# A change to a kernel

A Trainium2 kernel in raw Bass. Each change is traced through the code before it is run; then its result is given, and at the end why.

## The inputs

From the reference program:

~~~python
kernel_name = 'mk_adaln_d1_jaxref_r8_1b7f66'
_drawn_inputs = setup_inputs
def setup_inputs(seed: int=0):
    np.random.seed(seed)
    _w = jnp.asarray
    def _L0_attn_setup():
        import jax, jax.numpy as jnp
        import numpy as np
        B, T, C = (2, 256, 128)
        DIM, H = (128, 16)
        HD = DIM // H
        key = jax.random.key(seed)
        ks = jax.random.split(key, 6)
        s_in = 1.0 / np.sqrt(C)
        s_proj = 1.0 / np.sqrt(DIM)
        return {'x': jax.random.normal(ks[0], (B, T, C), dtype=jnp.float32), 'Wqkv': jax.random.normal(ks[1], (C, 3 * DIM), dtype=jnp.float32) * s_in, 'bqkv': jnp.zeros((3 * DIM,), dtype=jnp.float32), 'r_sigma': jnp.float32(0.1), 'Wproj': jax.random.normal(ks[2], (DIM, C), dtype=jnp.float32) * s_proj, 'bproj': jnp.zeros((C,), dtype=jnp.float32)}
    _L0_attn_in = _L0_attn_setup()
    def _L0_ffn_setup():
        import jax, jax.numpy as jnp
        import numpy as np
        B, T, D_IN, D_OUT = (4, 256, 128, 128)
        N_EXPERTS, N_ACTIVE = (8, 2)
        key = jax.random.key(seed)
        k1, k2, k3, k4, k5 = jax.random.split(key, 5)
        s_in = 1.0 / np.sqrt(D_IN)
        x = jax.random.normal(k1, (B, T, D_IN), dtype=jnp.float32)
        w_router = jax.random.uniform(k2, (N_EXPERTS, D_IN), jnp.float32, -s_in, s_in)
        b_router = jax.random.uniform(k3, (N_EXPERTS,), jnp.float32, -s_in, s_in)
        w_experts = jax.random.uniform(k4, (N_EXPERTS, D_OUT, D_IN), jnp.float32, -s_in, s_in)
        b_experts = jax.random.uniform(k5, (N_EXPERTS, D_OUT), jnp.float32, -s_in, s_in)
        return {'x': x, 'w_router': w_router, 'b_router': b_router, 'w_experts': w_experts, 'b_experts': b_experts}
    _L0_ffn_in = _L0_ffn_setup()
    _L0_c = _w((lambda *s: np.random.randn(*s).astype(np.float32) * 0.05)(16, 128))
    _L0_wmod = _w((lambda *s: np.random.randn(*s).astype(np.float32) * 0.05)(128, 6 * 128) * 128 ** (-0.5))
    _d = {'L0_attn_x': _L0_attn_in['x'], 'L0_attn_Wqkv': _L0_attn_in['Wqkv'], 'L0_attn_bqkv': _L0_attn_in['bqkv'], 'L0_attn_r_sigma': _L0_attn_in['r_sigma'], 'L0_attn_Wproj': _L0_attn_in['Wproj'], 'L0_attn_bproj': _L0_attn_in['bproj'], 'L0_ffn_w_router': _L0_ffn_in['w_router'], 'L0_ffn_b_router': _L0_ffn_in['b_router'], 'L0_ffn_w_experts': _L0_ffn_in['w_experts'], 'L0_ffn_b_experts': _L0_ffn_in['b_experts'], 'L0_c': _L0_c, 'L0_wmod': _L0_wmod}
    _x0 = _d['L0_attn_x']
    _d['L0_attn_x'] = jax.random.normal(jax.random.fold_in(jax.random.key(seed), 1), (16, 256, 128), dtype=_x0.dtype)
    del _x0
    return _d
def setup_inputs(seed=0):
    import zlib
    import numpy as np
    out = dict(_drawn_inputs(seed))
    spreads = {'L0_attn_bqkv': (0.0, 0.1), 'L0_attn_bproj': (0.0, 0.614)}
    factors = {'L0_ffn_b_experts': 8.0}
    for name, (base, spread) in spreads.items():
        noise = np.random.default_rng([zlib.crc32(name.encode()), seed]).standard_normal(out[name].shape)
        drawn = base * np.exp(spread * noise) if base else spread * noise
        out[name] = jnp.asarray(drawn.astype(out[name].dtype))
    for name, factor in factors.items():
        out[name] = (out[name] * factor).astype(out[name].dtype)
    return out
~~~

## The kernel

This version passes the check below. Parts that the changes do not touch are left out, as marked.

~~~python
from contextlib import ExitStack
import concourse.bass as bass
from concourse import mybir
F32 = mybir.dt.float32
F32R = mybir.dt.float32r
U32 = mybir.dt.uint32
ALU = mybir.AluOpType
ACT = mybir.ActivationFunctionType
AX = mybir.AxisListType
LN_EPS = 1e-5
GATE_MIN = 0.25
def adaln_block(nc, x, w_qkv, b_qkv, sigma, w_proj, b_proj, w_router, b_router, w_experts, b_experts, cond, w_mod, out):
    NB, T, C = x.shape
    P = 128
    NT = T // P
    NE = w_router.shape[0]
    HD = 8
    H = C // HD
    R = 4
    G = H // R
    ROWS = P // R
    VH = 40
    NC = 4
    EC = NE // NC
    STEPS = NE * NT
    NQKV = 3 * C
    NN = 2 * R * 2 * G
    xv = x.rearrange("b (p t) c -> b p (t c)", t=NT)
    ov = out.rearrange("b (p t) c -> b p (t c)", t=NT)
    rb_dram = nc.dram_tensor("rb_rows", [NB, 3 * C], F32).ap()
    with ExitStack() as ctx:
        def sb(name, shape, dt=F32):
            return ctx.enter_context(nc.sbuf_tensor(name, shape, dt))
        def sem(name):
            return ctx.enter_context(nc.semaphore(name))
        scores = ctx.enter_context(nc.psum_tensor("scores", [P, R, NT * T], F32))
        att_ps = ctx.enter_context(nc.psum_tensor("att_ps", [P, 512], F32))
        ffn_ps = ctx.enter_context(nc.psum_tensor("ffn_ps", [P, 512], F32))
        mid_ps = ctx.enter_context(nc.psum_tensor("mid_ps", [P, 512], F32))
        qkv_ps = ctx.enter_context(nc.psum_tensor("qkv_ps", [P, 512], F32))
        x_all = sb("x_all", [P, NB, NT * C])
        rb_all = sb("rb_all", [P, NB, 3 * C])
        ident = sb("ident", [P, P])
# ... lines 44 to 60 left out
        be_parts = sb("be_parts", [2 * NE, C], F32R)
# ... lines 62 to 91 left out
        probs = sb("probs", [P, G, R, NT * T])
        o_sb = sb("o_sb", [P, T])
        wg = sb("wg", [P, C])
        x2n = sb("x2n", [P, 2, NT * C])
        h2 = sb("h2", [P, T])
        h2_hi = sb("h2_hi", [P, 2, T], F32R)
        h2_lo = sb("h2_lo", [P, 2, T], F32R)
        logit = sb("logit", [P, NT, NE])
        top = sb("top", [P, NT, NE])
        topi = sb("topi", [P, NT, NE], U32)
        eq = sb("eq", [P, NT, 2, NE])
        mask = sb("mask", [P, 2, NT, 2, NE], F32R)
        mask_t = sb("mask_t", [2 * NE, T], F32R)
        acc = sb("acc", [P, 2, NT, C])
        gated = sb("gated", [P, 2, NT * C])
        prod = sb("prod", [P, NE // 2, NT, C])
        last_bias = sb("last_bias", [P, NT, C])
        ld_c = sem("ld_c")
        ld_mod = sem("ld_mod")
        ld_gate = sem("ld_gate")
        ld_x = sem("ld_x")
        ld_x0 = sem("ld_x0")
        ld_x1 = sem("ld_x1")
        ld_xb = (sem("ld_xb0"), sem("ld_xb1"))
        ld_qkv = sem("ld_qkv")
        ld_bq = sem("ld_bq")
        ld_sig = sem("ld_sig")
        ld_we = sem("ld_we")
        ld_wr = sem("ld_wr")
        ld_br = sem("ld_br")
        ld_be = sem("ld_be")
        ld_bp = sem("ld_bp")
# ... lines 124 to 186 left out
        bn2 = sem("bn2")
        ve2 = sem("ve2")
        rstd2 = sem("rstd2")
# ... lines 190 to 197 left out
        logit_ok = sem("logit_ok")
        top_ok = sem("top_ok")
        topi_ok = sem("topi_ok")
        eq_ok = sem("eq_ok")
        mask_ok = sem("mask_ok")
        m_ps = sem("m_ps")
        m_sb = sem("m_sb")
        b_ps = sem("b_ps")
        acc_init = sem("acc_init")
        f_ps = sem("f_ps")
        acc_step = sem("acc_step")
        gated_ok = sem("gated_ok")
        res_ok = sem("res_ok")
        prod_ok = sem("prod_ok")
        sum_ok = sem("sum_ok")
        bias_sb_ok = sem("bias_sb_ok")
        bias_res = sem("bias_res")
        last_gated = sem("last_gated")
        def has(b):
            return 0 <= b < NB
        def f_bank(b, c):
            if b <= NB - 4:
                return (qkv_ps, ffn_ps, att_ps if b < NB - 4 else qkv_ps, ffn_ps)[c][:, :]
            if b == NB - 3:
                return (qkv_ps, ffn_ps)[c % 2][:, :]
            if b == NB - 2:
                return (qkv_ps[:, :], scores[:, 0, :], scores[:, 1, :], scores[:, 3, :])[c]
            return (ffn_ps[:, :], att_ps[:, :], qkv_ps[:, :], scores[:, 0, :])[c]
        def x_bank(b):
            return qkv_ps[:, 0:T] if b < 2 else mid_ps[:, T:2 * T]
        def v_bank(b):
            return qkv_ps if b > 0 else ffn_ps
        def p_bank(b):
            return mid_ps if b < NB - 1 else scores[:, 2, :]
        def b_bank(b):
            return mid_ps[:, 0:NT * C] if b < NB - 1 else scores[:, 2, 0:NT * C]
        def norm_tile(b):
            return (slice(0, NN), slice(0, T)) if b == 0 else (slice(0, P), slice(0, P))
        def stacked(b):
            return 16 * (7 * (b // 2 + 1) - (2 if b % 2 == 0 else 0))
        def steps(b, n):
            return STEPS * b + n - (STEPS // 2 if b == NB - 1 else 0)
        hl_f = hl[:, :, :].bitcast(F32)
# ... lines 241 to 244 left out
        def _(sp):
            sp.dma_start(c_sb[:, :], cond).then_inc(ld_c, 16)
            sp.dma_start(w_mod_sb[:, 0:2 * C], w_mod[:, 0:2 * C]).then_inc(ld_mod, 16)
            sp.dma_start(bq_all[:, :], b_qkv.partition_broadcast(P)).then_inc(ld_bq, 16)
            sp.dma_start(x_all[:, 1, :], xv[1]).then_inc(ld_x0, 16)
            sp.dma_start(w_mod_sb[:, 2 * C:6 * C], w_mod[:, 2 * C:6 * C]).then_inc(ld_gate, 16)
            sp.dma_start(sig[:, 0:1], sigma.partition_broadcast(1)).then_inc(ld_sig, 16)
# ... lines 252 to 276 left out
                                     np_f[(2 * t + 1) * ROWS:(2 * t + 2) * ROWS, 0:P]).then_inc(done, 16)
            def step(k):
                if has(k + 1):
                    stack(k + 1)
                if k == -1:
                    sp.dma_start(x_all[:, 2:4, :], xv[2:4].rearrange("b p n -> p b n")).then_inc(ld_x1, 16)
                    sp.wait_ge(gates_ok, 2)
                    sp.dma_start(rb_dram, rb16[:, :]).then_inc(st_rb, 16)
                    sp.wait_ge(st_rb, 16)
                    sp.dma_start(rb_all[:, 0, :], rb_dram[0].partition_broadcast(P)).then_inc(ld_rb[0], 16)
                if has(k) and has(k + 1):
                    sp.dma_start(rb_all[:, k + 1, :], rb_dram[k + 1].partition_broadcast(P)).then_inc(ld_rb[(k + 1) % 2], 16)
                if k >= 0 and has(k + 4):
                    sp.dma_start(x_all[:, k + 4, :], xv[k + 4]).then_inc(ld_xb[k % 2], 16)
                if has(k - 3):
                    sp.wait_ge(res_ok, k - 2)
                    sp.dma_start(ov[k - 3], x_all[:, k - 3, :]).then_inc(stored, 16)
            for k in range(-1, NB + 3):
                step(k)
            sp.wait_ge(stored, 16 * NB)
        @block.gpsimd
        def _(pool):
            nc.gpsimd.memset(ident[:, :], 0.0).then_inc(ident_z, 1)
            pool.wait_ge(ident_z, 1)
            nc.gpsimd.affine_select(out=ident[:, :], in_=ident[:, :], compare_op=ALU.not_equal, fill=1.0, base=0,
                                    pattern=[[-1, P]], channel_multiplier=1).then_inc(ident_ok, 1)
            nc.gpsimd.memset(expo[:, :], -0.5).then_inc(expo_ok, 1)
            nc.gpsimd.memset(eps[:, :], LN_EPS * C).then_inc(expo_ok, 1)
            nc.gpsimd.iota(slot_e[:, :, :, :], [[0, NT], [0, 2], [1, NE]], base=0, channel_multiplier=0,
                           allow_small_or_imprecise_dtypes=True).then_inc(slot_ok, 1)
            pool.wait_ge(expo_ok, 2)
            pool.wait_ge(cols_ok, 1)
            def preset(par, half):
                nc.gpsimd.tensor_copy(st[:, par, :, half * T:(half + 1) * T],
                                      ones_col[:, half:half + 1].unsqueeze(1).broadcast_to([P, G, T])).then_inc(st_ok[par], 1)
            def rsqrt(n, b, par, bn, ve_ok, rstd_ok):
                pool.wait_ge(bn, b + 1)
                nc.gpsimd.tensor_tensor(ve[:, n, :], stats[:, n, par, 2:6:3], eps[:, :], ALU.add).then_inc(ve_ok, 1)
                pool.wait_ge(ve_ok, b + 1)
                nc.gpsimd.tensor_tensor(rstd[:, n, :], ve[:, n, :], expo[:, :], ALU.pow).then_inc(rstd_ok, 1)
            def normalise(b, par):
                pool.wait_ge(rstd1, b + 1)
                for t in range(NT):
                    i = nc.gpsimd.tensor_scalar(xn[:, par, t * C:(t + 1) * C], x_all[:, b, t * C:(t + 1) * C],
                                                stats[:, 0, par, 3 * t + 1:3 * t + 2], rstd[:, 0, t:t + 1], ALU.subtract, ALU.mult)
                i.then_inc(xn_ok, 1)
            def gate(b):
                par = b % 2
                pool.wait_ge(acc_step, STEPS * (b + 1))
                nc.gpsimd.tensor_tensor(gated[:, par, :].rearrange("p (t c) -> p t c", t=NT), acc[:, par, :, :],
                                        rb_all[:, b, 2 * C:3 * C].unsqueeze(1).broadcast_to([P, NT, C]), ALU.mult).then_inc(gated_ok, 1)
                pool.wait_ge(gated_ok, b + 1)
                nc.gpsimd.tensor_tensor(x_all[:, b, :], x_all[:, b, :], gated[:, par, :], ALU.add).then_inc(res_ok, 1)
            def weigh(k):
                par = k % 2
                pool.wait_ge(ld_rb[par], 16 * (k // 2 + 1))
                if k == 0:
                    pool.wait_ge(ld_proj, 16)
                else:
                    pool.wait_ge(proj_ps, k)
                nc.gpsimd.tensor_tensor(wg[:, :], wproj_sb[:, :], rb_all[:, k, 0:C], ALU.mult).then_inc(wg_ok, 1)
                xs = x_all[:, k, :].rearrange("p (t c) -> p t c", t=NT)
                nc.gpsimd.tensor_tensor(xs, xs, rb_all[:, k, C:2 * C].unsqueeze(1).broadcast_to([P, NT, C]), ALU.add).then_inc(xp_ok, 1)
            def step(k):
                par = k % 2
                if k < 0:
                    rsqrt(0, k + 2, par, bn1, ve1, rstd1)
                    if k == -2:
                        preset(0, 1)
                    if k == -1:
                        normalise(k + 2, par)
                        preset(1, 0)
                        preset(1, 1)
                        nc.gpsimd.memset(vpad[:, 1, :, :, :].rearrange("p t h w -> p (t h w)"), 0.0).then_inc(vpad1_ok, 1)
                if has(k + 1) and k >= 0:
                    pool.wait_ge(qkf_ok, k + 2)
                    nc.gpsimd.tensor_tensor(sq[:, :, :], qkf[:, :, :], qkf[:, :, :], ALU.mult).then_inc(sq_ok, 1)
                    pool.wait_ge(hi_ok, k + 2)
                    nc.gpsimd.tensor_tensor(hl[:, 1:4:2, :], qkf[:, :, :], hl_f[:, 0:4:2, :], ALU.subtract).then_inc(lo_ok, 1)
                if has(k - 1):
                    rsqrt(1, k - 1, (k + 1) % 2, bn2, ve2, rstd2)
                if has(k + 2) and k >= 0:
                    rsqrt(0, k + 2, par, bn1, ve1, rstd1)
                    normalise(k + 2, par)
                if has(k - 3):
                    gate(k - 3)
                if has(k):
                    weigh(k)
            def tail():
                b = NB - 1
                gate(b - 2)
                rsqrt(1, b, b % 2, bn2, ve2, rstd2)
                pool.wait_ge(h2_hi_ok, NB)
                nc.gpsimd.tensor_tensor(h2_lo[:, b % 2, :], h2[:, :], h2_hi[:, b % 2, :].bitcast(F32), ALU.subtract).then_inc(h2_parts, 1)
                q = (b - 1) % 2
                pool.wait_ge(acc_step, steps(b - 1, STEPS // 2))
                wide = gated[:, q, :].rearrange("p (t c) -> p t c", t=NT)
                for e in range(NE // 2):
                    pool.wait_ge(prod_ok, e + 1)
                    if e > 0:
                        pool.wait_ge(sum_ok, e)
                    nc.gpsimd.tensor_tensor(wide, wide if e > 0 else acc[:, q, :, :], prod[:, e, :, :], ALU.add).then_inc(sum_ok, 1)
                pool.wait_ge(sum_ok, NE // 2)
                nc.gpsimd.tensor_tensor(wide, wide, rb_all[:, b - 1, 2 * C:3 * C].unsqueeze(1).broadcast_to([P, NT, C]), ALU.mult).then_inc(gated_ok, 1)
                pool.wait_ge(gated_ok, b)
                nc.gpsimd.tensor_tensor(x_all[:, b - 1, :], x_all[:, b - 1, :], gated[:, q, :], ALU.add).then_inc(res_ok, 1)
                pool.wait_ge(bias_sb_ok, 1)
                nc.gpsimd.tensor_tensor(gated[:, b % 2, :].rearrange("p (t c) -> p t c", t=NT), last_bias[:, :, :],
                                        rb_all[:, b, 2 * C:3 * C].unsqueeze(1).broadcast_to([P, NT, C]), ALU.mult).then_inc(gated_ok, 1)
                pool.wait_ge(gated_ok, b + 1)
                nc.gpsimd.tensor_tensor(x_all[:, b, :], x_all[:, b, :], gated[:, b % 2, :], ALU.add).then_inc(bias_res, 1)
            preset(0, 0)
            for k in range(-2, NB):
                step(k)
            tail()
        @block.scalar
        def _(act):
            two_sigma = nc.alloc_register(mybir.EngineType.Activation, "two_sigma")
            nc.scalar.dma_start(x_all[:, 0, :], xv[0]).then_inc(ld_x, 16)
            nc.scalar.dma_start(wqkv_sb[:, :], w_qkv).then_inc(ld_qkv, 16)
            nc.scalar.preload_act_table(ACT.Exp)
            act.wait_ge(ct_ps, 1)
            nc.scalar.activation(silu_t[:, 0, :], ffn_ps[:, 0:NB], ACT.Exp, scale=-1.0).then_inc(c_exp, 1)
            def weights():
                act.wait_ge(ld_qkv, 16)
                for a in range(2):
                    i = nc.scalar.copy(wqk_sb[:, a, :].rearrange("p (r d g) -> p r d g", r=R, d=HD),
                                       wqkv_sb[:, a * C:(a + 1) * C].rearrange("p (r g d) -> p r d g", r=R, g=G))
                i.then_inc(wqk_ok, 1)
            def high_parts():
                act.wait_ge(qkf_ok, 1)
                nc.scalar.copy(hl[:, 0:4:2, :], qkf[:, :, :]).then_inc(hi_ok, 1)
            def norm_high(b):
                act.wait_ge(n_ps, b + 1)
                nc.scalar.copy(norm_hi[norm_tile(b)], qkv_ps[norm_tile(b)]).then_inc(nh_ok, 1)
            def first_low_rows():
                act.wait_ge(lo_ok, 1)
                act.wait_ge(st_ok[0], 2)
                nc.scalar.dma_start(st_f[2:P:4, 0, :, :], hl_f[:, 1:3, :]).then_inc(st_in[0], 16)
            def first_norm_rows():
                act.wait_ge(norm_ok, 1)
                nc.scalar.dma_start(st_f[3:P:16, 0, :, 0:T], np_f[0:NN // 2, :]).then_inc(st_in[0], 16)
            def exp(k, g, half):
                n = G * k + g
                act.wait_ge((qk_a, qk_b)[half], n + 1)
                if k > 0:
                    act.wait_ge(pv_done, n - G + 1)
                nc.scalar.activation(probs[:, g, 2 * half:2 * half + 2, :], scores[:, 2 * half:2 * half + 2, :], ACT.Exp,
                                     scale=two_sigma).then_inc((exp_a, exp_b)[half], 1)
            def start_acc(b):
                act.wait_ge(b_ps, b + 1)
                if b >= 2:
                    act.wait_ge(gated_ok, b - 1)
                nc.scalar.copy(acc[:, b % 2, :, :].rearrange("p t c -> p (t c)"), b_bank(b)).then_inc(acc_init, 1)
            def heads_out(b):
                act.wait_ge(pv_done, G * (b + 1))
                nc.scalar.copy(o_sb[:, :], att_ps[:, 0:T]).then_inc(o_ok, 1)
            def second_norm(b):
                act.wait_ge(x2t_ps, b + 1)
                if b > 0:
                    act.wait_ge(h2_parts, b)
                nc.scalar.activation(h2[:, :], mid_ps[:, 0:T], ACT.Identity, bias=shift_col[:, 1, b:b + 1],
                                     scale=scale_col[:, 1, b:b + 1]).then_inc(h2_ok, 1)
            def mask_rows(b):
                act.wait_ge(m_ps, b + 1)
                nc.scalar.copy(mask_t[:, :], mid_ps[0:2 * NE, 0:T]).then_inc(m_sb, 1)
            def step(k):
                if has(k):
                    exp(k, 0, 0)
                    exp(k, 0, 1)
                if has(k - 1):
                    heads_out(k - 1)
                if k == -1:
                    high_parts()
                    act.wait_ge(ld_sig, 16)
                    nc.scalar.mul(sig[:, 1:2], sig[:, 0:1], 2.0).then_inc(sig_ok, 1)
                    first_low_rows()
                    first_norm_rows()
                    act.wait_ge(sig_ok, 1)
                    nc.scalar.reg_load(two_sigma, sig[0:1, 1:2].bitcast(U32))
                    act.wait_ge(ld_be, 32)
                    nc.scalar.copy(be_hi[:, :], be_sb[:, :]).then_inc(be_hi_ok, 1)
                if has(k):
                    exp(k, 1, 0)
                    exp(k, 1, 1)
                if has(k + 1) and k >= 0:
                    norm_high(k + 1)
                if has(k):
                    exp(k, 2, 0)
                    exp(k, 2, 1)
                if has(k - 2):
                    start_acc(k - 2)
                if has(k):
                    exp(k, 3, 0)
                    exp(k, 3, 1)
                if has(k + 2):
                    act.wait_ge(xt_ps, k + 3)
                    if k == -2:
                        act.wait_ge(mod_sb, 2)
                    nc.scalar.activation(h1[:, :], x_bank(k + 2), ACT.Identity, bias=shift_col[:, 0, k + 2:k + 3],
                                         scale=scale_col[:, 0, k + 2:k + 3]).then_inc(h1_ok, 1)
                if has(k - 1):
                    second_norm(k - 1)
            def last():
                b = NB - 1
                exp(b, 0, 0)
                exp(b, 0, 1)
                heads_out(b - 1)
                exp(b, 1, 0)
                exp(b, 1, 1)
                mask_rows(b - 2)
                exp(b, 2, 0)
                start_acc(b - 2)
                exp(b, 2, 1)
                second_norm(b - 1)
                exp(b, 3, 0)
                exp(b, 3, 1)
            def products(b, c):
                act.wait_ge(f_ps, NC * b + c + 1)
                for e in range(EC):
                    for t in range(NT):
                        i = nc.scalar.mul(prod[:, EC * (c - NC // 2) + e, t, :], f_bank(b, c)[:, (t * EC + e) * C:(t * EC + e + 1) * C],
                                          mask[:, b % 2, t, 0, EC * c + e:EC * c + e + 1].bitcast(F32))
                    i.then_inc(prod_ok, 1)
            def tail():
                b = NB - 1
                mask_rows(b - 1)
                heads_out(b)
                start_acc(b - 1)
                products(b - 1, 2)
                second_norm(b)
                act.wait_ge(h2_ok, NB)
                nc.scalar.copy(h2_hi[:, b % 2, :], h2[:, :]).then_inc(h2_hi_ok, 1)
                products(b - 1, 3)
                mask_rows(b)
                act.wait_ge(b_ps, b + 1)
                nc.scalar.copy(last_bias[:, :, :].rearrange("p t c -> p (t c)"), b_bank(b)).then_inc(bias_sb_ok, 1)
            weights()
            for k in range(-2, NB - 1):
                step(k)
            last()
            tail()
        @block.vector
        def _(dve):
            v = nc.vector
            def columns():
                v.tensor_reduce(ones_col[:, 0:1], ident[:, 11:P:16], AX.X, ALU.add)
                v.tensor_reduce(ones_col[:, 1:2], ident[:, 3:P:16], AX.X, ALU.add).then_inc(cols_ok, 1)
            def silu():
                dve.wait_ge(c_exp, 1)
                v.tensor_scalar(silu_t[:, 0, :], silu_t[:, 0, :], 1.0, None, ALU.add).then_inc(c_den, 1)
                dve.wait_ge(c_den, 1)
                v.reciprocal(silu_t[:, 1, :], silu_t[:, 0, :]).then_inc(c_rec, 1)
                dve.wait_ge(c_rec, 1)
                v.tensor_tensor(s_t[:, :], ffn_ps[:, 0:NB], silu_t[:, 1, :], ALU.mult).then_inc(c_silu, 1)
            def modulation(n):
                dve.wait_ge((mod_ps, mod2_ps)[n], 1)
                cols = mid_ps[:, 2 * n * NB:2 * (n + 1) * NB].rearrange("p (m b) -> p m b", m=2)
                done = (mod_sb, mod2_sb)[n]
                v.tensor_copy(shift_col[:, n, :], cols[:, 0, :]).then_inc(done, 1)
                v.tensor_scalar(scale_col[:, n, :], cols[:, 1, :], 1.0, float(C) ** 0.5, ALU.add, ALU.mult).then_inc(done, 1)
            def first_normalise():
                dve.wait_ge(rstd1, 1)
# ... lines 540 to 543 left out
            def first_parts():
                dve.wait_ge(qkf_ok, 1)
                v.tensor_tensor(sq[:, :, :], qkf[:, :, :], qkf[:, :, :], ALU.mult).then_inc(sq_ok, 1)
                dve.wait_ge(hi_ok, 1)
                v.tensor_tensor(hl[:, 1:4:2, :], qkf[:, :, :], hl_f[:, 0:4:2, :], ALU.subtract).then_inc(lo_ok, 1)
            def bias_columns():
# ... lines 550 to 554 left out
                i.then_inc(bq_pick_ok, 1)
                v.tensor_reduce(nw_pick[:, :, :], ident[:, :].rearrange("p (r d g) -> p r g d", r=R, d=HD), AX.X, ALU.add).then_inc(nw_pick_ok, 1)
                dve.wait_ge(bq_pick_ok, 1)
                v.tensor_reduce(bqk_col[:, :], bq_pick[:, :, :], AX.X, ALU.add).then_inc(bqk_ok, 1)
                dve.wait_ge(nw_pick_ok, 1)
                for i in range(2):
                    n = v.tensor_scalar(nw[:, :, i, :], nw_pick[:, :, :], -0.5, None, ALU.mult)
                n.then_inc(nw_ok, 1)
                v.tensor_reduce(lo_col[:, :], ident[:, :].rearrange("p (m i g) -> p i m g", i=2, g=G)[:, 1, :, :], AX.XY, ALU.add, negate=True).then_inc(nw_ok, 1)
                v.tensor_reduce(be_col[:, :], ident[:, NE:2 * NE], AX.X, ALU.add, negate=True).then_inc(nw_ok, 1)
                v.tensor_copy(ident_r[:, :], ident[:, :]).then_inc(ident_r_ok, 1)
            def gate_rows():
                dve.wait_ge(gate_ps, 1)
# ... lines 568 to 570 left out
                dve.wait_ge(g_step, 2)
                v.scalar_tensor_tensor(g_up[:, :, :], gates, 0.0, g_up[:, :, :], ALU.is_ge, ALU.mult).then_inc(g_step, 1)
                v.scalar_tensor_tensor(g_down[:, :, :], gates, 0.0, g_down[:, :, :], ALU.is_lt, ALU.mult).then_inc(g_step, 1)
                dve.wait_ge(g_step, 4)
                dve.wait_ge(ld_bp, 16)
                v.tensor_tensor(rb16[:, 0:C], g_up[:, 0, :], g_down[:, 0, :], ALU.add).then_inc(g_step, 1)
                v.tensor_tensor(rb16[:, 2 * C:3 * C], g_up[:, 1, :], g_down[:, 1, :], ALU.add).then_inc(gates_ok, 1)
                dve.wait_ge(g_step, 5)
                v.tensor_tensor(rb16[:, C:2 * C], rb16[:, 0:C], bp16[:, :], ALU.mult).then_inc(gates_ok, 1)
            def expert_weights(half):
                if half == 0:
# ... lines 582 to 584 left out
                else:
                    v.tensor_copy(we_t[:, 512:2 * 512], mid_ps[:, :]).then_inc(wet_sb, 1)
                    dve.wait_ge(be_hi_ok, 1)
                    dve.wait_ge(nw_ok, 3)
                    v.scalar_tensor_tensor(be_parts[:, :], be_hi[:, :].bitcast(F32), be_col[0:2 * NE, :], be_sb[:, :], ALU.mult, ALU.add).then_inc(be_ok, 1)
            def ln_stats(n, b, par, done):
                v.bn_stats(stats[:, n, par, :], x_all[:, b, :].rearrange("p (t c) -> p c t", t=NT)).then_inc(done, 1)
            def experts(b, c):
                q = b % 2
                bank = f_bank(b, c)
                dve.wait_ge(f_ps, NC * b + c + 1)
                for e in range(EC):
                    for t in range(NT):
                        j = NT * (EC * c + e) + t
                        y = bank[:, (t * EC + e) * C:(t * EC + e + 1) * C]
                        m = mask[:, q, t, 0, EC * c + e:EC * c + e + 1].bitcast(F32)
                        if j < NT and b == NB - 1:
                            dve.wait_ge(gated_ok, b - 1)
                            dve.wait_ge(mask_ok, b + 1)
                            v.tensor_scalar(acc[:, q, t, :], y, m, None, ALU.mult).then_inc(acc_step, 1)
                            continue
                        if j < NT:
                            dve.wait_ge(acc_init, b + 1)
                        else:
                            dve.wait_ge(acc_step, steps(b, j - NT + 1))
                        v.scalar_tensor_tensor(acc[:, q, t, :], y, m, acc[:, q, t, :], ALU.mult, ALU.add).then_inc(acc_step, 1)
# ... lines 611 to 638 left out
            def first_residual(b):
                dve.wait_ge(proj_ps, b + 1)
                dve.wait_ge(xp_ok, b + 1)
                v.tensor_tensor(x_all[:, b, :], p_bank(b)[:, 0:NT * C], x_all[:, b, :], ALU.add).then_inc(x1_ok, 1)
            def second_stats(b):
                dve.wait_ge(x1_ok, b + 1)
                ln_stats(1, b, b % 2, bn2)
            def normalise(b):
                par = b % 2
                dve.wait_ge(rstd2, b + 1)
                for t in range(NT):
                    i = v.tensor_scalar(x2n[:, par, t * C:(t + 1) * C], x_all[:, b, t * C:(t + 1) * C],
                                        stats[:, 1, par, 3 * t + 1:3 * t + 2], rstd[:, 1, t:t + 1], ALU.subtract, ALU.mult)
                i.then_inc(x2n_ok, 1)
            def mask_rows(b):
                dve.wait_ge(m_ps, b + 1)
                v.tensor_copy(mask_t[:, :], mid_ps[0:2 * NE, 0:T]).then_inc(m_sb, 1)
            def split_h2(b):
                par = b % 2
                dve.wait_ge(h2_ok, b + 1)
                v.tensor_copy(h2_hi[:, par, :], h2[:, :]).then_inc(h2_hi_ok, 1)
                dve.wait_ge(h2_hi_ok, b + 1)
                v.tensor_tensor(h2_lo[:, par, :], h2[:, :], h2_hi[:, par, :].bitcast(F32), ALU.subtract).then_inc(h2_parts, 1)
            def choose(b):
                dve.wait_ge(r_ps, b + 1)
                if b == 0:
                    dve.wait_ge(ld_br, 16)
                    dve.wait_ge(slot_ok, 1)
                v.tensor_tensor(logit[:, :, :], mid_ps[:, 0:NT * NE].rearrange("p (t e) -> p t e", t=NT),
                                br_all[:, :].unsqueeze(1).broadcast_to([P, NT, NE]), ALU.add).then_inc(logit_ok, 1)
                dve.wait_ge(logit_ok, b + 1)
                for t in range(NT):
                    i = v.max(top[:, t, :], logit[:, t, :])
                i.then_inc(top_ok, 1)
                dve.wait_ge(top_ok, b + 1)
                for t in range(NT):
                    i = v.max_index(topi[:, t, :], top[:, t, :], logit[:, t, :])
                i.then_inc(topi_ok, 1)
                dve.wait_ge(topi_ok, b + 1)
                v.tensor_tensor(eq[:, :, :, :], slot_e[:, :, :, :], topi[:, :, 0:2].unsqueeze(3).broadcast_to([P, NT, 2, NE]),
                                ALU.is_equal).then_inc(eq_ok, 1)
                dve.wait_ge(eq_ok, b + 1)
                v.tensor_tensor(mask[:, b % 2, :, :, :], eq[:, :, 0:1, :].broadcast_to([P, NT, 2, NE]),
                                eq[:, :, 1:2, :].broadcast_to([P, NT, 2, NE]), ALU.add).then_inc(mask_ok, 1)
            def split_weights():
                dve.wait_ge(wet_sb, 1)
# ... lines 685 to 693 left out
            def step(k):
                if has(k - 3):
                    experts(k - 3, 1)
                if k < 0:
                    first_stats(k + 2)
                if k == -2:
                    silu()
                    first_normalise()
                    modulation(0)
                if k == -1:
                    bias_columns()
                if k == -1:
                    queries_keys(k + 1)
                if k == -1:
                    first_parts()
                    norm_rows(0)
                    values(0)
                    modulation(1)
                    gate_rows()
                    expert_weights(0)
                    queries_keys(1)
                    expert_weights(1)
                    return
                if k == -2:
                    return
                if has(k - 2):
                    choose(k - 2)
                if has(k + 1):
                    if k > 0:
                        queries_keys(k + 1)
                    high_parts(k + 1)
                if has(k - 3):
                    experts(k - 3, 2)
                if has(k - 1):
                    first_residual(k - 1)
                if has(k + 1):
                    norm_rows(k + 1)
                if has(k - 1):
                    second_stats(k - 1)
                if has(k + 2):
                    first_stats(k + 2)
                if has(k - 2):
                    mask_rows(k - 2)
                if has(k - 1):
                    normalise(k - 1)
                if has(k - 2):
                    split_h2(k - 2)
                if has(k + 1):
                    values(k + 1)
                if has(k - 3):
                    experts(k - 3, 3)
                if k == 0:
                    split_weights()
                if has(k - 2):
                    experts(k - 2, 0)
            def last():
                b = NB - 1
                experts(b - 3, 1)
                choose(b - 2)
                split_h2(b - 2)
                first_residual(b - 1)
                second_stats(b - 1)
                experts(b - 3, 2)
                normalise(b - 1)
                experts(b - 3, 3)
                experts(b - 2, 0)
                choose(b - 1)
                split_h2(b - 1)
                experts(b - 2, 1)
                experts(b - 2, 2)
            def tail():
                b = NB - 1
                first_residual(b)
                second_stats(b)
                experts(b - 2, 3)
                normalise(b)
                experts(b - 1, 0)
                choose(b)
                experts(b - 1, 1)
                for c in range(NC):
                    experts(b, c)
                par = b % 2
                dve.wait_ge(acc_step, steps(b, STEPS))
                v.tensor_tensor(acc[:, par, :, :], acc[:, par, :, :], rb_all[:, b, 2 * C:3 * C].unsqueeze(1).broadcast_to([P, NT, C]),
                                ALU.mult).then_inc(last_gated, 1)
                dve.wait_ge(last_gated, 1)
                dve.wait_ge(bias_res, 1)
                v.tensor_tensor(x_all[:, b, :], x_all[:, b, :], acc[:, par, :, :].rearrange("p t c -> p (t c)"), ALU.add).then_inc(res_ok, 1)
            dve.wait_ge(ident_ok, 1)
            columns()
            v.memset(vpad[:, 0, :, :, :].rearrange("p t h w -> p (t h w)"), 0.0).then_inc(vpad_ok, 1)
            for k in range(-2, NB - 1):
                step(k)
            last()
            tail()
        @block.tensor
        def _(pe):
            def warm_up(n):
                for _ in range(n):
                    pe.matmul(scores[:, R - 1, 0:P], ident[:, :], ident[:, :], start=True, stop=True)
            def fill(n):
                pe.wait_ge(wr_sb_ok, 1)
                for _ in range(n):
                    pe.matmul(att_ps[:, 0:P], ident[:, :], ident[:, :], start=True, stop=True)
            def modulation():
                pe.wait_ge(ident_ok, 1)
                warm_up(3)
                pe.wait_ge(ld_c, 16)
                pe.transpose(ffn_ps[:, 0:NB], c_sb[:, :], ident[0:NB, 0:NB]).then_inc(ct_ps, 1)
                warm_up(4)
                pe.wait_ge(c_silu, 1)
                pe.wait_ge(ld_mod, 16)
                for m in range(2):
                    i = pe.matmul(mid_ps[:, m * NB:(m + 1) * NB], w_mod_sb[:, m * C:(m + 1) * C], s_t[:, :], start=True, stop=True)
                i.then_inc(mod_ps, 1)
# ... lines 809 to 817 left out
            def expert_weights():
# ... lines 819 to 822 left out
                for e in range(NE):
                    pe.transpose((ffn_ps, mid_ps)[e // 4][:, (e % 4) * C:(e % 4 + 1) * C], we_sb[:, e, :], ident[:, :])
                pe.transpose(att_ps[:, 2 * C:2 * C + NE], wr_sb[:, :], ident[0:NE, 0:NE]).then_inc(wet_ps, 1)
            def qk_scores(k, g):
                n = G * k + g
                par = k % 2
                if g == 0:
                    pe.wait_ge(st_in[par], stacked(k))
                if n > 0:
                    pe.wait_ge(exp_a, n)
                else:
                    pe.wait_ge(g_step, 4)
                for t in range(NT):
                    for r in range(R):
                        rows = slice(r * ROWS, (r + 1) * ROWS)
                        if t == 0 and r == 2 and n > 0:
                            pe.wait_ge(exp_b, n)
                        i = pe.matmul(scores[:, r, t * T:(t + 1) * T], st[rows, par, g, t * P:(t + 1) * P],
                                      st[rows, par, g, T:2 * T], start=True, stop=True)
                        if t == NT - 1 and r % 2 == 1:
                            i.then_inc((qk_a, qk_b)[r // 2], 1)
            def pv(b, g, halves=range(NT)):
                if 0 in halves:
                    pe.wait_ge(exp_a, G * b + g + 1)
                    pe.wait_ge(exp_b, G * b + g + 1)
                    if g == 0:
                        pe.wait_ge(v_ok, b + 1)
                        if b > 0:
                            pe.wait_ge(o_ok, b)
                            if 3 <= b < NB - 1:
                                pe.wait_ge(acc_step, STEPS * (b - 3) + 3 * EC * NT)
                        else:
                            pe.wait_ge(wr_sb_ok, 1)
                for t in halves:
                    for r in range(R):
                        heads = vpad[:, b % 2, t, r * G:(r + 1) * G, :].rearrange("p h w -> p (h w)")
                        i = pe.matmul(att_ps[r * ROWS:(r + 1) * ROWS, 0:T], heads[:, g * ROWS:(g + 1) * ROWS],
                                      probs[:, g, r, t * T:(t + 1) * T], start=(g == 0 and t == 0), stop=(g == G - 1 and t == NT - 1))
                if NT - 1 in halves:
                    i.then_inc(pv_done, 1)
            def strips(n=R):
                return [slice(j * (P // n), (j + 1) * (P // n)) for j in range(n)]
            def qk_rows(b):
                pe.wait_ge(h1_ok, b + 1)
                if b >= 4:
                    pe.wait_ge(acc_step, STEPS * (b - 4) + EC * NT)
                elif b >= 2:
                    pe.wait_ge(v_ok, b)
# ... lines 871 to 924 left out
            def router(b):
                pe.wait_ge(h2_ok, b + 1)
                for t in range(NT):
                    tokens = h2[:, t * P:(t + 1) * P]
                    for m in strips(R if b < NB - 1 else 1):
                        i = pe.matmul(mid_ps[m, t * NE:(t + 1) * NE], tokens[:, m], wr_t[:, :], start=True, stop=True)
                i.then_inc(r_ps, 1)
            def turn_mask(b):
                if b == 0:
                    pe.wait_ge(ident_r_ok, 1)
                pe.wait_ge(mask_ok, b + 1)
                if b < NB - 2:
                    pe.wait_ge(x1_ok, b + 2)
                for t in range(NT):
                    i = pe.transpose(mid_ps[0:2 * NE, t * P:(t + 1) * P].bitcast(F32R),
                                     mask[:, b % 2, t, :, :].rearrange("p a e -> p (a e)"), ident_r[:, :])
                i.then_inc(m_ps, 1)
            def expert_bias(b):
                pe.wait_ge(m_sb, b + 1)
                if b == 0:
                    pe.wait_ge(be_ok, 1)
                for t in range(NT):
                    i = pe.matmul(b_bank(b)[:, t * C:(t + 1) * C], mask_t[:, t * P:(t + 1) * P], be_parts[:, :], start=True, stop=True)
                i.then_inc(b_ps, 1)
            def experts(b, c):
                if c == 0:
                    pe.wait_ge(h2_parts, b + 1)
                    if b == 0:
                        pe.wait_ge(we_ok, 1)
                if b <= NB - 4 and c == 0:
                    pe.wait_ge(v_ok, b + 4)
                elif b <= NB - 4 and c == 2 and b < NB - 4:
                    pe.wait_ge(o_ok, b + 3)
                elif b <= NB - 4 and c == 1:
                    if b > 0:
                        pe.wait_ge(acc_step, steps(b, 0))
                elif b <= NB - 3:
                    pe.wait_ge(acc_step, steps(b, 0 if c == 0 else (c - 1) * EC * NT) if c < 2 else steps(b, (c - 1) * EC * NT))
                elif b == NB - 2 and c == 0:
                    pe.wait_ge(acc_step, steps(b - 1, 3 * EC * NT))
                elif b == NB - 1 and c != 1:
                    pe.wait_ge(acc_step, (steps(b - 2, STEPS), 0, steps(b - 1, EC * NT), steps(b - 1, 2 * EC * NT))[c])
                for t in range(NT):
                    dst = f_bank(b, c)[:, t * EC * C:(t + 1) * EC * C]
                    hi, lo = h2_hi[:, b % 2, t * P:(t + 1) * P], h2_lo[:, b % 2, t * P:(t + 1) * P]
                    es = slice(c * EC * C, (c + 1) * EC * C)
                    pe.matmul(dst, hi, we_hi[:, es], start=True, stop=False)
                    pe.matmul(dst, lo, we_hi[:, es], start=False, stop=False)
                    i = pe.matmul(dst, hi, we_lo[:, es], start=False, stop=True)
                i.then_inc(f_ps, 1)
# ... lines 975 to 981 left out
            def step(k):
                if k == -1:
                    start()
                    return
                if k == -2:
                    turn_x(0)
                    warm_up(1)
                    return
                qk_scores(k, 0)
                if has(k - 1):
                    pv(k - 1, 2, (1,))
                if has(k - 2):
                    router(k - 2)
                if has(k - 1):
                    pv(k - 1, 3)
                if has(k + 1):
                    qk_rows(k + 1)
                qk_scores(k, 1)
                if has(k - 3):
                    experts(k - 3, 2)
                    experts(k - 3, 3)
                if has(k - 1):
                    project(k - 1)
                if has(k + 1):
                    norms(k + 1)
                qk_scores(k, 2)
                if has(k - 2):
                    turn_mask(k - 2)
                pv(k, 0)
                if has(k + 1):
                    values(k + 1)
                pv(k, 1)
                if has(k - 2):
                    expert_bias(k - 2)
                qk_scores(k, 3)
                pv(k, 2, (0,))
                if has(k - 2):
                    experts(k - 2, 0)
                if has(k - 1):
                    turn_x2(k - 1)
                if has(k + 2):
                    turn_x(k + 2)
                if has(k - 2):
                    experts(k - 2, 1)
            def last():
                b = NB - 1
                qk_scores(b, 0)
                pv(b - 1, 2, (1,))
                router(b - 2)
                pv(b - 1, 3)
                qk_scores(b, 1)
                project(b - 1)
                experts(b - 3, 2)
                experts(b - 3, 3)
                turn_mask(b - 2)
                qk_scores(b, 2)
                pv(b, 0)
                expert_bias(b - 2)
                experts(b - 2, 0)
                turn_x2(b - 1)
                pv(b, 1)
                qk_scores(b, 3)
                router(b - 1)
                pv(b, 2)
                experts(b - 2, 1)
                experts(b - 2, 2)
                turn_mask(b - 1)
            def tail():
                b = NB - 1
                pv(b, 3)
                expert_bias(b - 1)
                project(b)
                experts(b - 2, 3)
                experts(b - 1, 0)
                experts(b - 1, 1)
                experts(b - 1, 2)
                turn_x2(b)
                experts(b - 1, 3)
                router(b)
                experts(b, 0)
                experts(b, 1)
                turn_mask(b)
                experts(b, 2)
                expert_bias(b)
                experts(b, 3)
            modulation()
            for k in range(-2, NB - 1):
                step(k)
            last()
            tail()
_INS = ['L0_attn_x', 'L0_attn_Wqkv', 'L0_attn_bqkv', 'L0_attn_r_sigma', 'L0_attn_Wproj', 'L0_attn_bproj',
        'L0_ffn_w_router', 'L0_ffn_b_router', 'L0_ffn_w_experts', 'L0_ffn_b_experts', 'L0_c', 'L0_wmod']
def kernel(**inputs):
    import numpy as _np
    import concourse.bacc as _bacc
    from concourse import mybir as _mybir
    from concourse.bass_utils import run_bass_kernel_spmd as _run
    nc = _bacc.Bacc("TRN2", target_bir_lowering=False, num_devices=1)
    arrays, args = {}, []
    for name in _INS:
# ... lines 1082 to 1085 left out
        args.append(nc.dram_tensor(f"in_{name}_dram", a.shape, _mybir.dt.from_np(a.dtype), kind="ExternalInput").ap())
    shape = inputs['L0_attn_x'].shape
    args.append(nc.dram_tensor("out_dram", shape, _mybir.dt.float32, kind="ExternalOutput").ap())
# ... lines 1089 to 1092 left out
~~~

## The check

Each version is built for the chip and then run in the instruction-level simulator with its race detector on. The run must end, and the outputs must be finite and agree with the reference within bounds. A version can fail by a data race, a semaphore race, a deadlock, NaN or inf, wrong values, a read of memory that it has not written, or a refusal by the build. The simulator fills memory that was never written with NaN and refuses most reads of bytes that still belong to an earlier tile.

## Change 1, to the kernel above

~~~diff
--- before.py
+++ after.py
@@ -104,8 +104,7 @@
         mask_t = sb("mask_t", [2 * NE, T], F32R)
         acc = sb("acc", [P, 2, NT, C])
         gated = sb("gated", [P, 2, NT * C])
-        prod = sb("prod", [P, NE // 2, NT, C])
-        last_bias = sb("last_bias", [P, NT, C])
+        prod = sb("prod", [P, NE, NT, C])
         ld_c = sem("ld_c")
         ld_mod = sem("ld_mod")
         ld_gate = sem("ld_gate")
@@ -210,9 +209,9 @@
         res_ok = sem("res_ok")
         prod_ok = sem("prod_ok")
         sum_ok = sem("sum_ok")
-        bias_sb_ok = sem("bias_sb_ok")
-        bias_res = sem("bias_res")
-        last_gated = sem("last_gated")
+        last_ps = sem("last_ps")
+        last_step = sem("last_step")
+        last_ok = sem("last_ok")
         def has(b):
             return 0 <= b < NB
         def f_bank(b, c):
@@ -289,7 +288,10 @@
                 if k >= 0 and has(k + 4):
                     sp.dma_start(x_all[:, k + 4, :], xv[k + 4]).then_inc(ld_xb[k % 2], 16)
                 if has(k - 3):
-                    sp.wait_ge(res_ok, k - 2)
+                    if k - 3 == NB - 1:
+                        sp.wait_ge(last_ok, 1)
+                    else:
+                        sp.wait_ge(res_ok, k - 2)
                     sp.dma_start(ov[k - 3], x_all[:, k - 3, :]).then_inc(stored, 16)
             for k in range(-1, NB + 3):
                 step(k)
@@ -364,27 +366,24 @@
                     weigh(k)
             def tail():
                 b = NB - 1
+                rsqrt(1, b, b % 2, bn2, ve2, rstd2)
                 gate(b - 2)
-                rsqrt(1, b, b % 2, bn2, ve2, rstd2)
                 pool.wait_ge(h2_hi_ok, NB)
                 nc.gpsimd.tensor_tensor(h2_lo[:, b % 2, :], h2[:, :], h2_hi[:, b % 2, :].bitcast(F32), ALU.subtract).then_inc(h2_parts, 1)
                 q = (b - 1) % 2
-                pool.wait_ge(acc_step, steps(b - 1, STEPS // 2))
                 wide = gated[:, q, :].rearrange("p (t c) -> p t c", t=NT)
-                for e in range(NE // 2):
+                for e in range(1, NE // 2):
                     pool.wait_ge(prod_ok, e + 1)
-                    if e > 0:
-                        pool.wait_ge(sum_ok, e)
-                    nc.gpsimd.tensor_tensor(wide, wide if e > 0 else acc[:, q, :, :], prod[:, e, :, :], ALU.add).then_inc(sum_ok, 1)
+                    if e > 1:
+                        pool.wait_ge(sum_ok, e - 1)
+                    nc.gpsimd.tensor_tensor(wide, wide if e > 1 else prod[:, 0, :, :], prod[:, e, :, :], ALU.add).then_inc(sum_ok, 1)
+                pool.wait_ge(acc_step, steps(b, 0))
+                pool.wait_ge(sum_ok, NE // 2 - 1)
+                nc.gpsimd.tensor_tensor(wide, wide, acc[:, q, :, :], ALU.add).then_inc(sum_ok, 1)
                 pool.wait_ge(sum_ok, NE // 2)
                 nc.gpsimd.tensor_tensor(wide, wide, rb_all[:, b - 1, 2 * C:3 * C].unsqueeze(1).broadcast_to([P, NT, C]), ALU.mult).then_inc(gated_ok, 1)
                 pool.wait_ge(gated_ok, b)
                 nc.gpsimd.tensor_tensor(x_all[:, b - 1, :], x_all[:, b - 1, :], gated[:, q, :], ALU.add).then_inc(res_ok, 1)
-                pool.wait_ge(bias_sb_ok, 1)
-                nc.gpsimd.tensor_tensor(gated[:, b % 2, :].rearrange("p (t c) -> p t c", t=NT), last_bias[:, :, :],
-                                        rb_all[:, b, 2 * C:3 * C].unsqueeze(1).broadcast_to([P, NT, C]), ALU.mult).then_inc(gated_ok, 1)
-                pool.wait_ge(gated_ok, b + 1)
-                nc.gpsimd.tensor_tensor(x_all[:, b, :], x_all[:, b, :], gated[:, b % 2, :], ALU.add).then_inc(bias_res, 1)
             preset(0, 0)
             for k in range(-2, NB):
                 step(k)
@@ -492,10 +491,11 @@
                 exp(b, 3, 0)
                 exp(b, 3, 1)
             def products(b, c):
+                p = EC * (c - NC // 2) + NE // 2 * (b - NB + 2)
                 act.wait_ge(f_ps, NC * b + c + 1)
                 for e in range(EC):
                     for t in range(NT):
-                        i = nc.scalar.mul(prod[:, EC * (c - NC // 2) + e, t, :], f_bank(b, c)[:, (t * EC + e) * C:(t * EC + e + 1) * C],
+                        i = nc.scalar.mul(prod[:, p + e, t, :], f_bank(b, c)[:, (t * EC + e) * C:(t * EC + e + 1) * C],
                                           mask[:, b % 2, t, 0, EC * c + e:EC * c + e + 1].bitcast(F32))
                     i.then_inc(prod_ok, 1)
             def tail():
@@ -503,14 +503,14 @@
                 mask_rows(b - 1)
                 heads_out(b)
                 start_acc(b - 1)
-                products(b - 1, 2)
                 second_norm(b)
                 act.wait_ge(h2_ok, NB)
                 nc.scalar.copy(h2_hi[:, b % 2, :], h2[:, :]).then_inc(h2_hi_ok, 1)
+                products(b - 1, 2)
                 products(b - 1, 3)
                 mask_rows(b)
-                act.wait_ge(b_ps, b + 1)
-                nc.scalar.copy(last_bias[:, :, :].rearrange("p t c -> p (t c)"), b_bank(b)).then_inc(bias_sb_ok, 1)
+                products(b, 2)
+                products(b, 3)
             weights()
             for k in range(-2, NB - 1):
                 step(k)
@@ -750,10 +750,10 @@
                 b = NB - 1
                 experts(b - 3, 1)
                 choose(b - 2)
-                split_h2(b - 2)
+                experts(b - 3, 2)
                 first_residual(b - 1)
                 second_stats(b - 1)
-                experts(b - 3, 2)
+                split_h2(b - 2)
                 normalise(b - 1)
                 experts(b - 3, 3)
                 experts(b - 2, 0)
@@ -770,15 +770,18 @@
                 experts(b - 1, 0)
                 choose(b)
                 experts(b - 1, 1)
-                for c in range(NC):
-                    experts(b, c)
+                experts(b, 0)
+                experts(b, 1)
                 par = b % 2
-                dve.wait_ge(acc_step, steps(b, STEPS))
+                dve.wait_ge(last_ps, 1)
+                dve.wait_ge(acc_step, steps(b, STEPS // 2))
+                wide = acc[:, par, :, :].rearrange("p t c -> p (t c)")
+                v.tensor_tensor(wide, wide, b_bank(b), ALU.add).then_inc(last_step, 1)
+                dve.wait_ge(last_step, 1)
                 v.tensor_tensor(acc[:, par, :, :], acc[:, par, :, :], rb_all[:, b, 2 * C:3 * C].unsqueeze(1).broadcast_to([P, NT, C]),
-                                ALU.mult).then_inc(last_gated, 1)
-                dve.wait_ge(last_gated, 1)
-                dve.wait_ge(bias_res, 1)
-                v.tensor_tensor(x_all[:, b, :], x_all[:, b, :], acc[:, par, :, :].rearrange("p t c -> p (t c)"), ALU.add).then_inc(res_ok, 1)
+                                ALU.mult).then_inc(last_step, 1)
+                dve.wait_ge(last_step, 2)
+                v.tensor_tensor(x_all[:, b, :], x_all[:, b, :], wide, ALU.add).then_inc(last_ok, 1)
             dve.wait_ge(ident_ok, 1)
             columns()
             v.memset(vpad[:, 0, :, :, :].rearrange("p t h w -> p (t h w)"), 0.0).then_inc(vpad_ok, 1)
@@ -944,8 +947,16 @@
                 if b == 0:
                     pe.wait_ge(be_ok, 1)
                 for t in range(NT):
-                    i = pe.matmul(b_bank(b)[:, t * C:(t + 1) * C], mask_t[:, t * P:(t + 1) * P], be_parts[:, :], start=True, stop=True)
-                i.then_inc(b_ps, 1)
+                    i = pe.matmul(b_bank(b)[:, t * C:(t + 1) * C], mask_t[:, t * P:(t + 1) * P], be_parts[:, :],
+                                  start=b < NB - 1 or t == 0, stop=b < NB - 1)
+                if b < NB - 1:
+                    i.then_inc(b_ps, 1)
+            def last_sum():
+                for e in range(NE // 2):
+                    pe.wait_ge(prod_ok, NE // 2 + e + 1)
+                    i = pe.matmul(b_bank(NB - 1), ident[:, :], prod[:, NE // 2 + e, :, :].rearrange("p t c -> p (t c)"),
+                                  start=False, stop=e == NE // 2 - 1)
+                i.then_inc(last_ps, 1)
             def experts(b, c):
                 if c == 0:
                     pe.wait_ge(h2_parts, b + 1)
@@ -1029,9 +1040,9 @@
                 pv(b - 1, 2, (1,))
                 router(b - 2)
                 pv(b - 1, 3)
+                experts(b - 3, 2)
                 qk_scores(b, 1)
                 project(b - 1)
-                experts(b - 3, 2)
                 experts(b - 3, 3)
                 turn_mask(b - 2)
                 qk_scores(b, 2)
@@ -1062,8 +1073,9 @@
                 experts(b, 1)
                 turn_mask(b)
                 experts(b, 2)
+                experts(b, 3)
                 expert_bias(b)
-                experts(b, 3)
+                last_sum()
             modulation()
             for k in range(-2, NB - 1):
                 step(k)
~~~

### Trace

1. Hunks in order, with NB=16, NE=8, NC=4, EC=2, NT=2, STEPS=16.
   - Buffers: `prod` grows to [P,8,2,128] and `last_bias` goes.
   - Semaphores: `bias_sb_ok`, `bias_res`, `last_gated` become `last_ps`, `last_step`, `last_ok`.
   - SP: the store of batch 15 waits `last_ok`.
   - Pool tail: `rsqrt(1,15)` moves before `gate(13)`. The batch 14 sum starts from products and adds `acc` last. The bias block goes.
   - ACT: `products` gets index `p`. The tail runs `second_norm` and the `h2_hi` copy first and adds `products(15,2)` and `products(15,3)`; the bias copy goes.
   - DVE last(): `experts(12,2)` moves up and `split_h2(13)` down. The tail keeps only `experts(15,0)` and `experts(15,1)`, then three adds/multiplies.
   - PE: `expert_bias(15)` opens a group in scores bank 2 and `last_sum` adds to it. `experts(12,2)` and `experts(15,3)` move earlier.

2. Space: `prod` goes from 4096 to 8192 bytes per partition and `last_bias` frees 1024, so growth is 3072. Some allocations are left out, so no total can be formed. The semaphore count is unchanged.

3. Product slots. For b=14, p = 2(c-2) + 4·0, giving 0 and 2. For b=15 the second term is 4, giving 4 and 6. Slots 0..7 are each written once. `prod_ok` rises by one per e: 1..4 for batch 14, 5..8 for batch 15. `last_sum` waits 5, 6, 7, 8 before reading slots 4, 5, 6, 7. Both t writes precede the increment on the FIFO scalar queue.

4. Pool sum. e=1 waits `prod_ok` 2, which covers slots 0 and 1, and raises `sum_ok` to 1. e=2 waits `prod_ok` 3 and `sum_ok` 1. e=3 waits 4 and 2, leaving `sum_ok` 3. Next comes `acc_step` ≥ steps(15,0) = 240-8 = 232, equal to 224+8 from DVE `experts(14,0)` and `experts(14,1)`. The wait `sum_ok` ≥ 3 is met, the `acc` add makes it 4, and the multiply waits 4. Could the first write to `gated[:,0]` hit a live read? Its last reader is gate(12) on Pool, and Pool's own `wait_ge(gated_ok, b + 1)` in gate(13), met by a later Pool multiply, covers that read. `gated_ok` was 14 after gate(13), so it reaches 15 and `wait_ge(gated_ok, b)` is exact.

5. Waits on removed increments. `gated_ok` now ends at 15; the largest remaining wait is Pool's 15, with DVE using 14 and ACT at most 13. `res_ok` ends at 15, and SP needs 15 for batch 14. `b_ps` ends at 15, and the last printed wait is `start_acc(14)`, needing 15. `acc_step` ends at 232+8 = 240, exactly the DVE wait steps(15,8). `experts(15,3)` on PE waits steps(14,8) = 232. No wait is left short.

6. ACT reorder. Formerly `products(14,2)` waited `f_ps` 59 before `h2_hi[:,1]` was overwritten. Is PE's read of `h2_hi[:,1]` for batch 13 still closed? `second_norm(15)` waits `x2t_ps` 16, and `turn_x2(15)` is issued after `experts(13,3)` and `experts(14,2)`. Matmuls complete in program order, so those reads are over. `h2_lo[:,1]` is written by Pool after `h2_hi_ok` 16, covered by the same chain. DVE's read of `h2` in `split_h2(14)` is covered by `h2_parts` 15.

7. ACT's new reads. `products(15,2)` waits `f_ps` 63, and `products(15,3)` waits 64. The masks come from DVE `choose(15)`. ACT has passed `m_ps` 16, raised after PE waited `mask_ok` 16, so the mask is ordered. The banks read are qkv_ps and scores 0, and nothing on PE touches those after `experts(15,3)`. Reuse before that: qkv_ps was read for (14,0), closed by 228; scores 0 was read for (14,1), closed by 232.

8. PSUM group. `project(15)` uses scores bank 2, read by `first_residual(15)`. That read precedes `choose(15)`, hence `mask_ok` 16, `m_ps` and `m_sb` 16, on which `expert_bias(15)` waits. Its t=0 matmul has `start=True` on columns 0:128. Does t=1 with `start=False` add to old projection data in 128:256? The Trainium skill's PSUM page says the first matmul clears the bits of the whole 2 KiB bank over its quadrants, so t=1 finds clear bits and overwrites. All 128 partitions are covered. `last_sum` then finds bits set over 0:256 and adds. No other matmul goes to bank 2 in between, since `experts(15,3)` uses bank 0 and precedes the group.

9. Operands of `last_sum`: `ident` and `prod` are both F32, K=128, 256 output columns (1 KiB), in one bank. An identity product adds the token rows in place, so layout (t c) matches the bias layout t*C. `ident` was completed long before (`ident_ok`).

10. DVE finish. `wide` + `b_bank(15)` has one PSUM input, allowed, and waits `last_ps` 1, the last matmul of the group. The two following instructions wait `last_step` 1 and 2. `rb_all[:,15]` is ordered through Pool's `xp_ok` 16. Pool no longer writes `x_all[:,15]` after `weigh(15)`. SP stores after `last_ok`. The sum holds experts 0..3 from `acc`, and 4..7 plus bias from PSUM, each once.

11. last() moves. PE `experts(12,2)` writes qkv_ps, with wait steps(12,4) = 196, met by DVE `experts(12,0)` at the end of step(14). `experts(12,0)` had waited `v_ok` 16, so the values are out of that bank. `f_ps` order stays 51, 52. DVE `experts(12,2)` needs 51, which PE now issues before `qk_scores(15,1)`; no cycle. `split_h2(13)` feeds `experts(13,0)` and ACT `second_norm(14)`. DVE's preceding `first_residual(14)` needs `project(14)`, and PE reaches it without `h2_parts` 14. The bodies of `project` and `turn_x2` are left out and are not guessed at; `choose(13)` still precedes `first_residual(14)`.

12. Tail cycle hunt. Pool `rsqrt(1,15)` waits `bn2` 16, from DVE `second_stats(15)`, which needs `proj_ps` 16 and `xp_ok` 16; both come from earlier queue positions. `gate(13)` waits 224, from DVE `experts(13,3)`, which precedes `normalise(15)`. PE `expert_bias(15)` needs ACT `mask_rows(15)`, behind products(14,3), whose `f_ps` 60 is earlier on PE. `last_sum` needs `products(15,3)`, whose `f_ps` 64 precedes it. The chain runs forward.

13. Weighing. No printed line gives a fault. The riskiest new access is the t=1 bias matmul without a start, into columns that held projection data; it is closed by the whole-bank clear of t=0's `start=...t == 0`. The remaining doubt lies in the unseen waits in `project` and `turn_x2`. The forecast is that this version should pass.

Verdict before the run: it passes the check (chance of passing: 86 in 100).

### Result

The version passed the check.

## Why change 1 passed

A near version failed with a semaphore race:

~~~text
SemaphoreRace: DVE (I-2495) increments semaphore 205:res_ok from 15 to 16 and is not ordered after SP (I-284)'s wait for it >= 15, which can be met by Pool (I-674) (incremented it to 15) and also by this update: on hardware the wait may pass after either.
~~~

From that version to this one:

~~~diff
--- before.py
+++ after.py
@@ -212,4 +212,5 @@
         last_ps = sem("last_ps")
         last_step = sem("last_step")
+        last_ok = sem("last_ok")
         def has(b):
             return 0 <= b < NB
@@ -288,5 +289,8 @@
                     sp.dma_start(x_all[:, k + 4, :], xv[k + 4]).then_inc(ld_xb[k % 2], 16)
                 if has(k - 3):
-                    sp.wait_ge(res_ok, k - 2)
+                    if k - 3 == NB - 1:
+                        sp.wait_ge(last_ok, 1)
+                    else:
+                        sp.wait_ge(res_ok, k - 2)
                     sp.dma_start(ov[k - 3], x_all[:, k - 3, :]).then_inc(stored, 16)
             for k in range(-1, NB + 3):
@@ -500,8 +504,8 @@
                 heads_out(b)
                 start_acc(b - 1)
-                products(b - 1, 2)
                 second_norm(b)
                 act.wait_ge(h2_ok, NB)
                 nc.scalar.copy(h2_hi[:, b % 2, :], h2[:, :]).then_inc(h2_hi_ok, 1)
+                products(b - 1, 2)
                 products(b - 1, 3)
                 mask_rows(b)
@@ -747,8 +751,8 @@
                 experts(b - 3, 1)
                 choose(b - 2)
-                split_h2(b - 2)
+                experts(b - 3, 2)
                 first_residual(b - 1)
                 second_stats(b - 1)
-                experts(b - 3, 2)
+                split_h2(b - 2)
                 normalise(b - 1)
                 experts(b - 3, 3)
@@ -778,5 +782,5 @@
                                 ALU.mult).then_inc(last_step, 1)
                 dve.wait_ge(last_step, 2)
-                v.tensor_tensor(x_all[:, b, :], x_all[:, b, :], wide, ALU.add).then_inc(res_ok, 1)
+                v.tensor_tensor(x_all[:, b, :], x_all[:, b, :], wide, ALU.add).then_inc(last_ok, 1)
             dve.wait_ge(ident_ok, 1)
             columns()
@@ -1037,7 +1041,7 @@
                 router(b - 2)
                 pv(b - 1, 3)
+                experts(b - 3, 2)
                 qk_scores(b, 1)
                 project(b - 1)
-                experts(b - 3, 2)
                 experts(b - 3, 3)
                 turn_mask(b - 2)
~~~

The easiest place to break was the completion count that the last two output stores wait on. In this version Pool alone raises `res_ok`, up to 15, and SP's `sp.wait_ge(res_ok, k - 2)` needs 15 for batch 14. Batch 15 has its own semaphore: DVE's final add ends in `.then_inc(last_ok, 1)` and SP uses `sp.wait_ge(last_ok, 1)`.

In the near version that same DVE add (I-2495) raised `res_ok`. Nothing put it after Pool's fifteenth increment (I-674), so SP's wait (I-284) for 15 could be met by fourteen Pool increments plus DVE's. SP could then store `x_all[:, 14, :]` before Pool's residual add.

The passing kernel before the change also raised `res_ok` from DVE. There, `dve.wait_ge(bias_res, 1)` protected it: Pool raised `bias_res` after its batch 14 `res_ok` increment, with waits in between. Change 1 removed that chain along with the bias block, so the last add needed either another ordering or, as here, a separate semaphore.

The rule comes from the message: an increment that could meet a wait meant for another engine's increment must be ordered after that wait or after the increments that the wait counts. The code shows that `last_ok` has one producer and one waiter.

The trace in hindsight. The forecast was right. Step 5 came nearest to the deciding point: "`res_ok` ends at 15, and SP needs 15 for batch 14", with step 10 adding that SP stores after `last_ok`. Both count correctly, but neither asks whether a second engine could supply the fifteenth increment, so the hazard of the near version is closed without being named. Step 8's PSUM group holds on the printed lines; step 6's reuse of `h2_hi` also rests on `turn_x2`, whose body is left out. Step 11 leaves `project` and `turn_x2` open because their bodies are left out. The pass settles, for the simulator, that the unseen waits there cause no fault; it settles nothing about the chip.

To carry over. When a change removes a handshake between two engines that raise one counting semaphore, check whether that handshake fixed the order of their increments; a correct final count does not show that each wait is met by the intended producer.
